# Row-wise first product with PE turns for the first 32 overflow slots of each expert, and a separate hidden buffer for the overflow block

A Trainium2 kernel in raw Bass, reviewed for correctness before it was run.

## The reference

~~~python
import numpy as np
import jax
import jax.numpy as jnp
def _softmax(x, axis=-1):
    return jax.nn.softmax(x, axis=axis)
def _gelu(x):
    return jax.nn.gelu(x, approximate=True)
def _silu(x):
    return jax.nn.silu(x)
def _sigmoid(x):
    return jax.nn.sigmoid(x)
def _layernorm(x, axis=-1, eps=1e-05):
    m = jnp.mean(x, axis=axis, keepdims=True)
    v = jnp.var(x, axis=axis, keepdims=True)
    return (x - m) / jnp.sqrt(v + eps)
def _scatter_add(tgt, idx, src, axis=0):
    return tgt.at[idx].add(src)
def _segment_sum(src, seg, n):
    return jax.ops.segment_sum(src, seg, n)
kernel_name = 'mk_flamingo_gated_d1_seqx_r4_ab3ac4'
def setup_inputs(seed: int=0):
    np.random.seed(seed)
    _w = jnp.asarray
    def _rec_inputs():
        import jax
        import jax.numpy as jnp
        _rk = jax.random.key(seed)
        x = -7.109e-05 + 0.9999 * jax.random.normal(jax.random.fold_in(_rk, 1), (4, 512, 512), jnp.float32)
        _lenS = 512 - jax.random.randint(jax.random.fold_in(_rk, 7), (4,), 0, max(1, 512 // 4) + 1, jnp.int32)
        _lenS2 = 512 - jax.random.randint(jax.random.fold_in(_rk, 8), (4,), 0, max(1, 512 // 4) + 1, jnp.int32)
        _ctx_2048P = jax.random.normal(jax.random.fold_in(_rk, 11), (4, 16, 512), jnp.float32)
        _ctx_2048c = jax.random.dirichlet(jax.random.fold_in(_rk, 511), 0.3 * jnp.ones((16,), jnp.float32), (4, 512))
        _ctx_2048t = jnp.einsum('bsk,bkd->bsd', _ctx_2048c, _ctx_2048P)
        _ctx_2048t = _ctx_2048t * jax.lax.rsqrt(jnp.mean(jnp.square(_ctx_2048t)) + 1e-12) * 0.953939
        ctx_2048 = -3.05549e-07 + 0.0199987 * (_ctx_2048t + 0.3 * jax.random.normal(jax.random.fold_in(_rk, 611), (4, 512, 512), jnp.float32))
        _g = jax.random.normal(jax.random.fold_in(_rk, 9001), (2, 1), jnp.float32)
        _g = jnp.sign(_g) * jnp.maximum(jnp.abs(_g), 1.0) + (_g == 0) * 1.0
        g_xattn = _g[0]
        g_ffn = _g[1]
        return (x, ctx_2048, g_xattn, g_ffn)
    x, ctx_2048, g_xattn, g_ffn = _rec_inputs()
    def _L0_xattn_setup():
        import jax, jax.numpy as jnp
        import numpy as np
        FP8_MAX = 448.0
        ACT_EPS = 0.0001
        W_EPS = 1e-06
        BLK = 128
        def quant_dequant_act_1x128(x):
            E, M, K = x.shape
            xb = x.reshape(E, M, K // BLK, BLK)
            amax = jnp.max(jnp.abs(xb), axis=-1, keepdims=True)
            safe = jnp.maximum(amax, ACT_EPS)
            q = (xb * (FP8_MAX / safe)).astype(jnp.float8_e4m3fn)
            return (q.astype(jnp.float32) * (safe / FP8_MAX)).reshape(E, M, K)
        def quant_dequant_weight_128x128(w):
            E, N, K = w.shape
            wb = w.reshape(E, N // BLK, BLK, K // BLK, BLK)
            amax = jnp.max(jnp.abs(wb), axis=(2, 4), keepdims=True)
            safe = jnp.maximum(amax, W_EPS)
            q = (wb * (FP8_MAX / safe)).astype(jnp.float8_e4m3fn)
            return (q.astype(jnp.float32) * (safe / FP8_MAX)).reshape(E, N, K)
        key = jax.random.key(seed)
        kx, kw = jax.random.split(key)
        E, M, K, N = (8, 1024, 512, 512)
        x = jax.random.normal(kx, (E, M, K), dtype=jnp.float32)
        weight = jax.random.normal(kw, (E, N, K), dtype=jnp.float32) * 0.02
        return {'x': x, 'weight': weight}
    _L0_xattn_all = _L0_xattn_setup()
    _L0_xattn_in = {k: v for k, v in _L0_xattn_all.items() if k in ()}
    del _L0_xattn_all
    def _L0_ffn_setup():
        import jax, jax.numpy as jnp
        import numpy as np
        import math
        D_MODEL = 512
        D_FF = 2048
        NUM_EXPERTS = 8
        TOP_K = 2
        CAPACITY_FACTOR = 1.25
        BATCH, SEQ = (4, 512)
        def _moe_forward(x, Wg, w1, w2):
            B, T, d = x.shape
            S = B * T
            E, K = (NUM_EXPERTS, TOP_K)
            C = math.ceil(CAPACITY_FACTOR * S * K / E)
            xr = x.reshape(S, d)
            probs = jax.nn.softmax(xr @ Wg, axis=-1)
            gate_vals, expert_idx = jax.lax.top_k(probs, K)
            flat_e = expert_idx.reshape(-1)
            oh = jax.nn.one_hot(flat_e, E, dtype=jnp.int32)
            pos = jnp.sum((jnp.cumsum(oh, axis=0) - 1) * oh, axis=1)
            kept = pos < C
            i = jnp.arange(S * K)
            slot = i % K * S + i // K
            sentinel = S * K
            pos_w = jnp.where(kept, pos, C)
            dispatch_mask = jnp.full((E, C), sentinel, dtype=jnp.int32)
            dispatch_mask = dispatch_mask.at[flat_e, pos_w].set(slot.astype(jnp.int32), mode='drop')
            combine_weights = (gate_vals * kept.reshape(S, K)).T
            dispatched = xr[dispatch_mask.reshape(-1) % S].reshape(E, C, d)
            h = jax.nn.relu(jnp.einsum('ecd,edf->ecf', dispatched, w1))
            expert_out = jnp.einsum('ecf,efd->ecd', h, w2)
            rerouted = jnp.zeros((S * K + 1, d), dtype=expert_out.dtype)
            rerouted = rerouted.at[dispatch_mask.reshape(-1)].set(expert_out.reshape(-1, d))
            rerouted = rerouted[:-1].reshape(K, S, d)
            out = jnp.einsum('ks,ksm->sm', combine_weights, rerouted)
            return out.reshape(B, T, d)
        key = jax.random.key(seed)
        k1, k2, k3, k4 = jax.random.split(key, 4)
        x = jax.random.normal(k1, (BATCH, SEQ, D_MODEL), dtype=jnp.float32)
        Wg = jax.random.normal(k2, (D_MODEL, NUM_EXPERTS), dtype=jnp.float32) * 0.02
        w1 = jax.random.normal(k3, (NUM_EXPERTS, D_MODEL, D_FF), dtype=jnp.float32) * 0.02
        w2 = jax.random.normal(k4, (NUM_EXPERTS, D_FF, D_MODEL), dtype=jnp.float32) * 0.02
        return {'x': x, 'Wg': Wg, 'w1': w1, 'w2': w2}
    _L0_ffn_all = _L0_ffn_setup()
    _L0_ffn_in = {k: v for k, v in _L0_ffn_all.items() if k in ('Wg', 'w1', 'w2')}
    del _L0_ffn_all
    return {'x': x, 'ctx_2048': ctx_2048, 'g_xattn': g_xattn, 'g_ffn': g_ffn, 'L0_ffn_Wg': _L0_ffn_in['Wg'], 'L0_ffn_w1': _L0_ffn_in['w1'], 'L0_ffn_w2': _L0_ffn_in['w2']}
def reference(x, ctx_2048, g_xattn, g_ffn, L0_ffn_Wg, L0_ffn_w1, L0_ffn_w2):
    import jax
    import jax.numpy as jnp
    def _L0_xattn_ref(x, weight):
        import jax, jax.numpy as jnp
        import numpy as np
        FP8_MAX = 448.0
        ACT_EPS = 0.0001
        W_EPS = 1e-06
        BLK = 128
        def quant_dequant_act_1x128(x):
            E, M, K = x.shape
            xb = x.reshape(E, M, K // BLK, BLK)
            amax = jnp.max(jnp.abs(xb), axis=-1, keepdims=True)
            safe = jnp.maximum(amax, ACT_EPS)
            q = (xb * (FP8_MAX / safe)).astype(jnp.float8_e4m3fn)
            return (q.astype(jnp.float32) * (safe / FP8_MAX)).reshape(E, M, K)
        def quant_dequant_weight_128x128(w):
            E, N, K = w.shape
            wb = w.reshape(E, N // BLK, BLK, K // BLK, BLK)
            amax = jnp.max(jnp.abs(wb), axis=(2, 4), keepdims=True)
            safe = jnp.maximum(amax, W_EPS)
            q = (wb * (FP8_MAX / safe)).astype(jnp.float8_e4m3fn)
            return (q.astype(jnp.float32) * (safe / FP8_MAX)).reshape(E, N, K)
        xq = quant_dequant_act_1x128(x)
        wq = quant_dequant_weight_128x128(weight)
        return jnp.einsum('emk,enk->emn', xq, wq)
    def _L0_ffn_ref(x, Wg, w1, w2):
        import jax, jax.numpy as jnp
        import numpy as np
        import math
        D_MODEL = 512
        D_FF = 2048
        NUM_EXPERTS = 8
        TOP_K = 2
        CAPACITY_FACTOR = 1.25
        BATCH, SEQ = (4, 512)
        def _moe_forward(x, Wg, w1, w2):
            B, T, d = x.shape
            S = B * T
            E, K = (NUM_EXPERTS, TOP_K)
            C = math.ceil(CAPACITY_FACTOR * S * K / E)
            xr = x.reshape(S, d)
            probs = jax.nn.softmax(xr @ Wg, axis=-1)
            gate_vals, expert_idx = jax.lax.top_k(probs, K)
            flat_e = expert_idx.reshape(-1)
            oh = jax.nn.one_hot(flat_e, E, dtype=jnp.int32)
            pos = jnp.sum((jnp.cumsum(oh, axis=0) - 1) * oh, axis=1)
            kept = pos < C
            i = jnp.arange(S * K)
            slot = i % K * S + i // K
            sentinel = S * K
            pos_w = jnp.where(kept, pos, C)
            dispatch_mask = jnp.full((E, C), sentinel, dtype=jnp.int32)
            dispatch_mask = dispatch_mask.at[flat_e, pos_w].set(slot.astype(jnp.int32), mode='drop')
            combine_weights = (gate_vals * kept.reshape(S, K)).T
            dispatched = xr[dispatch_mask.reshape(-1) % S].reshape(E, C, d)
            h = jax.nn.relu(jnp.einsum('ecd,edf->ecf', dispatched, w1))
            expert_out = jnp.einsum('ecf,efd->ecd', h, w2)
            rerouted = jnp.zeros((S * K + 1, d), dtype=expert_out.dtype)
            rerouted = rerouted.at[dispatch_mask.reshape(-1)].set(expert_out.reshape(-1, d))
            rerouted = rerouted[:-1].reshape(K, S, d)
            out = jnp.einsum('ks,ksm->sm', combine_weights, rerouted)
            return out.reshape(B, T, d)
        return _moe_forward(x, Wg, w1, w2)
    x = x + jnp.tanh(g_xattn[0]) * _L0_xattn_ref(_layernorm(x, axis=-1), ctx_2048)
    x = x + jnp.tanh(g_ffn[0]) * _L0_ffn_ref(_layernorm(x, axis=-1), L0_ffn_Wg, L0_ffn_w1, L0_ffn_w2)
    return x
_drawn_inputs = setup_inputs
def setup_inputs(seed=0):
    import zlib
    import numpy as np
    out = dict(_drawn_inputs(seed))
    spreads = {}
    factors = {}
    for name, (base, spread) in spreads.items():
        noise = np.random.default_rng([zlib.crc32(name.encode()), seed]).standard_normal(out[name].shape)
        drawn = base * np.exp(spread * noise) if base else spread * noise
        out[name] = jnp.asarray(drawn.astype(out[name].dtype))
    for name, factor in factors.items():
        out[name] = (out[name] * factor).astype(out[name].dtype)
    return out
~~~

## The kernel before

This version passed the check below.

Parts that the change does not touch are left out, as marked.

~~~python
from contextlib import ExitStack
import concourse.bass as bass
from concourse import mybir
F32 = mybir.dt.float32
F16 = mybir.dt.float16
I32 = mybir.dt.int32
ALU = mybir.AluOpType
ACT = mybir.ActivationFunctionType
X = mybir.AxisListType.X
P = 128
B, T, D = 4, 512, 512
E, F = 8, 2048
S = B * T
C = 640
MT = T // P
NT = S // P
KD = D // P
NF = F // P
NS = C // P
WIDE = 512
FULL = WIDE // P
REST = C - WIDE
PART = 32
PARTS = REST // PART
ORDER = [0, 1, FULL, 2, 3]
EPS = 1e-5
FP8_MAX = 448.0
ACT_EPS, W_EPS = 1e-4, 1e-6
EXPONENT = 0x7F800000
TOP_MANTISSA = 0x00400000
SNAP = 2.0 ** 20
SNAP_MIN = 1.5 * 2.0 ** 14
W_TOP = 32.0
W_LEAST = 2.0 ** -100
GATE_SCALE = 2.0 ** 14
SKIP = 4096.0
def need(eng, sem, value):
    if not isinstance(value, int) or value > 0:
        eng.wait_ge(sem, value)
def alone(eng, sem):
    eng.sem_inc(sem, 1)
class Chain:
    def __init__(self, eng, sem, base, steps):
        self.eng, self.sem, self.base, self.steps, self.n = eng, sem, base, steps, 0
    def step(self, ins):
        ins.then_inc(self.sem, 1)
        self.n += 1
        self.eng.wait_ge(self.sem, self.base + self.n)
    def end(self):
        assert self.n == self.steps, (self.n, self.steps)
def build(nc, x, ctx_in, g_xattn, g_ffn, wg, w1, w2, out, xsplit):
    with ExitStack() as stack:
        def sb(name, shape, dt):
            return stack.enter_context(nc.sbuf_tensor(name, shape, dt))
        def ps(name, shape, dt):
            return stack.enter_context(nc.psum_tensor(name, shape, dt))
        def sem(name):
            return stack.enter_context(nc.semaphore(name))
        x_t = x.rearrange("b (m p) d -> p (b m) d", p=P)
        ctx_t = ctx_in.rearrange("b (m p) d -> b p m d", p=P)
        out_t = out.rearrange("b (m p) d -> b p m d", p=P)
        out_rows = out.rearrange("b t d -> (b t) d")
        xsplit_t = xsplit.rearrange("(b m p) c -> b p m c", p=P, m=MT)
        w1_t = w1.rearrange("e (k p) f -> e p k f", p=P)
        w2_t = w2.rearrange("e (f p) d -> e p f d", p=P)
        wg_t = wg.rearrange("(k p) e -> p k e", p=P)
        w1_stage = sb("w1_stage", [P, KD, F], F32)
        w2_stage = sb("w2_stage", [P, NF, D], F32)
        w1_split = sb("w1_split", [P, 2, KD, F], F16)
        KB = 256
        region = sb("region", [P, 102 * KB], F32)
        def cut(start_kib, kib, dt=F32):
            piece = region[:, start_kib * KB:(start_kib + kib) * KB]
            return piece if dt == F32 else piece.bitcast(dt)
        w2_split = cut(0, 32, F16).rearrange("p (h f d) -> p h f d", h=2, f=NF)
        hidden = cut(32, 40, F16).rearrange("p (h f c) -> p h f c", h=2, f=NF)
        xT = cut(72, 10, F16).rearrange("p (j c) -> p j c", j=2 * KD)
        x_slots = cut(82, 10, F16).rearrange("p (s c) -> p s c", s=NS)
        acc = cut(92, 10).rearrange("p (s d) -> p s d", s=NS)
        x_all = cut(0, 32).rearrange("p (i d) -> p i d", i=NT)
        xq = cut(32, 8)
        snap = cut(40, 8)
        cq = cut(48, 8)
        xqT = cut(56, 8).rearrange("p (k t) -> p k t", k=KD)
        cqT = cut(64, 8).rearrange("p (k t) -> p k t", k=KD)
        xn = cut(72, 8).rearrange("p (m d) -> p m d", m=MT)
        xn_split = cut(80, 8, F16).rearrange("p (m h d) -> p m h d", m=MT, h=2)
        xnT = cut(88, 8).rearrange("p (k t) -> p k t", k=KD)
        logits, prob, chosen, count_a, count_b, pos = (
            cut(96, 3)[:, j * NT * E:(j + 1) * NT * E].rearrange("p (i e) -> p i e", i=NT) for j in range(6))
        ident32 = cut(99, 1)[:, 0:P]
        gates = cut(100, 2)[0:E, :]
        ident16 = sb("ident16", [P, P], F16)
        before = sb("before", [P, P], F16)
        ones16 = sb("ones16", [P, P], F16)
        lower_e = sb("lower_e", [P, E, E], F32)
        slot_iota = sb("slot_iota", [P, C], F16)
        wg_sb = sb("wg_sb", [P, KD, E], F32)
        gains = sb("gains", [P, 2], F32)
# ... lines 100 to 121 left out
        c_up = sb("c_up", [P, MT * KD], F32)
        chosen16 = sb("chosen16", [P, NT, E], F16)
        loads = sb("loads", [P, E], I32)
        row_a = sb("row_a", [P, NT], F32)
        slots = sb("slots", [P, E, NT], F32)
        marks = sb("marks", [P, E, NT, 3], F16)
        slot_now = sb("slot_now", [P, NT], F32)
        marks_now = sb("marks_now", [P, NT, 3], F16)
        onehot = sb("onehot", [P, 2, C], F16)
        found = sb("found", [P, NS, 3], F32)
        empty = sb("empty", [P, NS], F32)
        row_next = sb("row_next", [P, NS], I32)
        back_next = sb("back_next", [P, NS], I32)
        back_now = sb("back_now", [P, NS], I32)
        gate_next = sb("gate_next", [P, NS], F32)
        gate_now = sb("gate_now", [P, NS], F32)
        gate_rest = sb("gate_rest", [P, 2], F32)
        is_small = sb("is_small", [P, E], F32)
        top1 = sb("top1", [P, NF], F32)
        top2 = sb("top2", [P, KD], F32)
        peak = sb("peak", [P, 2], F32)
        peak_all = sb("peak_all", [P, 2], F32)
        unit = sb("unit", [P, 2], F32)
        w_scale = sb("w_scale", [P, 2], F32)
        w_unscale = sb("w_unscale", [P, 2], F32)
        above = cut(32, 4).rearrange("p (i e f) -> p i e f", i=NT, e=E)
        equal = cut(36, 4).rearrange("p (i e f) -> p i e f", i=NT, e=E)
        mm1 = [ps(f"mm1_{i}", [P, 2, 512], F32) for i in range(2)]
        mm2 = [ps(f"mm2_{i}", [P, D], F32) for i in range(2)]
        marks_ps = ps("marks_ps", [P, 512], F32)
        xT_ps = ps("xT_ps", [P, 2 * KD, P], F16)
        def products(f):
            return mm1[0][:, f % 2, :]
        rest1 = mm1[1][:, 0, :].rearrange("p (f c) -> p f c", f=NF)
        rest2 = mm1[1][:, 1, :]
        turn = [mm1[k // 2][:, k % 2, :] for k in range(KD)]
        prod = [mm2[0][:, :], mm2[1][:, :], xT_ps[:, :, :].rearrange("p j t -> p (j t)").bitcast(F32), marks_ps[:, :]]
        xT_banks = [xT_ps, mm2[0][:, :].bitcast(F16).rearrange("p (j t) -> p j t", j=2 * KD)]
        gates_ps = turn[0][0:E, :]
        logit_ps = turn[1][:, 0:MT * E].rearrange("p (m e) -> p m e", m=MT)
        within_ps = marks_ps[:, 0:NT * E].rearrange("p (i e) -> p i e", i=NT)
        total_ps = mm1[0][:, 0, 0:NT * E].rearrange("p (i e) -> p i e", i=NT)
        found_ps = marks_ps[:, 0:NS * 3].rearrange("p (s c) -> p s c", s=NS)
        names = """x_first x_rest ctx_landed consts_in w1_in0 w1_in1 w1_in2 w1_in3 w2_in0 w2_in1
        w2_in2 w2_in3 rows_out split_out split_free const_base consts tanh_ready
        x_up_ready x_upped c_up_ready c_upped x_rounded ln1 var1 std1_ready centred ctop ctop_all xq_ready cq_ready xT_turned cT_turned xqT_ready
        cqT_ready prod_done prod_read ln2 var2 std2_ready norm_scale xn_ready xn_hi split_ready
        xnT_turned xnT_ready gates_done gates_kept logits_done logits_read route exp_in exp_out chosen_ready counts_done loads_ready
        pool_passed dve_passed pe_passed picked onehot_ready found_done found_read idx_ready
        peak1_in peak1_out peak2_in peak2_out scale1_ready scale2_ready scaling
        peaked now_ready w1_hi w1_lo w2_hi w2_lo mm1_done hidden_hi hidden_done mm2_done combined
        turned_slots sp_passed rest_first rest_more rest_hi rest_lo rest2_done rest2_read rest_sum""".split()
        q = {n: sem(n) for n in names}
        w1_in = [q[f"w1_in{k}"] for k in range(KD)]
        w2_in = [q[f"w2_in{k}"] for k in range(KD)]
        x_got = [sem(f"x_got{s}") for s in range(NS)]
        acc_got = [sem(f"acc_got{s}") for s in range(NS)]
        xT_in = [sem(f"xT_in{s}") for s in range(NS)]
        rows_back = [sem(f"rows_back{s}") for s in range(NS)]
        LN1_STEPS, LN1_HEAD, LN2_STEPS = 19, 2, 7
        FIND_STEPS, SCALE_STEPS = 3, 3
        WF = NF // KD
        block = stack.enter_context(nc.Block())
        @block.sync
        def _(sp):
            sp.dma_start(x_all[:, 0:MT, :], x_t[:, 0:MT, :]).then_inc(q["x_first"], 16)
            sp.dma_start(cq.rearrange("p (m d) -> p m d", m=MT), ctx_t[0]).then_inc(q["ctx_landed"], 16)
            sp.dma_start(x_all[:, MT:NT, :], x_t[:, MT:NT, :]).then_inc(q["x_rest"], 16)
            def load_w1(e, after):
                for k in range(KD):
                    if after is not None:
                        sp.wait_ge(q["w1_lo"], after + k + 1)
                    sp.dma_start(w1_stage[:, k, :], w1_t[e, :, k, :]).then_inc(w1_in[k], 16)
            def load_w2(e, after):
                for k in range(KD):
                    if after is not None:
                        sp.wait_ge(q["w2_lo"], after + WF * (k + 1))
                    sp.dma_start(w2_stage[:, WF * k:WF * (k + 1), :],
# ... lines 200 to 218 left out
            def turn_slots(n):
                sp.wait_ge(q["mm1_done"], n * NF)
                alone(sp, q["sp_passed"])
                for s in range(NS):
                    if s == FULL:
                        sp.wait_ge(q["rest_first"], n)
                        alone(sp, q["sp_passed"])
                        sp.wait_ge(q["rest_more"], n * (PARTS - 1))
                        alone(sp, q["sp_passed"])
                    sp.wait_ge(x_got[s], 16 * n + 16)
                    alone(sp, q["sp_passed"])
                    sp.dma_start_transpose(xT[:, :, s * P:(s + 1) * P], x_slots[:, s, :]).then_inc(xT_in[s], 16)
            sp.wait_ge(x_got[NS - 1], 16)
            with nc.sync.Fori(0, E - 1) as e:
# ... lines 233 to 236 left out
        def _(pool):
            pool.dma_start(wg_sb[:, :, :], wg_t).then_inc(q["consts_in"], 16)
            pool.dma_start(gains[:, 0:1], g_xattn.unsqueeze(0).broadcast_to([P, 1])).then_inc(q["consts_in"], 16)
            pool.dma_start(gains[:, 1:2], g_ffn.unsqueeze(0).broadcast_to([P, 1])).then_inc(q["consts_in"], 16)
            for t, v in ((ident32, 0.0), (ident16, 0.0), (before, 0.0), (ones16, 1.0), (lower_e, 0.0)):
                last = nc.gpsimd.memset(t[:], v)
            last.then_inc(q["const_base"], 1)
            pool.wait_ge(q["const_base"], 1)
            for t in (ident32, ident16):
                nc.gpsimd.affine_select(out=t[:, :], in_=t[:, :], compare_op=ALU.not_equal, fill=1.0, base=0,
                                        pattern=[[-1, P]], channel_multiplier=1)
# ... lines 248 to 283 left out
            def gather_x(n, first=False):
                pool.wait_ge(q["idx_ready"], n + 1)
                if not first:
                    for s in range(NS):
                        pool.wait_ge(xT_in[s], 16 * n)
# ... lines 289 to 328 left out
        def _(pe):
            def turn_inputs(b):
                pe.wait_ge(q["cq_ready"], b + 1)
                for k in range(KD):
                    for m in range(MT):
                        mm = pe.transpose(turn[k][:, m * P:(m + 1) * P], cq[:, (m * KD + k) * P:(m * KD + k + 1) * P],
                                          ident32[:, :])
                    mm.then_inc(q["cT_turned"], 1)
                pe.wait_ge(q["xq_ready"], b + 1)
                for k in range(KD):
                    pe.wait_ge(q["cqT_ready"], b * KD + k + 1)
                    for m in range(MT):
                        mm = pe.transpose(turn[k][:, m * P:(m + 1) * P], xq[:, (m * KD + k) * P:(m * KD + k + 1) * P],
                                          ident32[:, :])
                    mm.then_inc(q["xT_turned"], 1)
                pe.wait_ge(q["xqT_ready"], b * KD + KD)
            def attend(b):
                for m in range(MT):
                    need(pe, q["prod_read"], (b - 1) * MT + m + 1)
                    for k in range(KD):
                        mm = pe.matmul(prod[m], xqT[:, k, m * P:(m + 1) * P], cqT[:, k, :],
                                       start=(k == 0), stop=(k == KD - 1))
                    mm.then_inc(q["prod_done"], 1)
            def turn_logits(b):
                pe.wait_ge(q["gates_kept"], b + 1)
                alone(pe, q["pe_passed"])
                for m in range(MT):
                    mm = pe.transpose(logit_ps[:, m, :], gates[:, m * P:(m + 1) * P], ident32[0:E, 0:E])
                mm.then_inc(q["logits_done"], 1)
            def router(b, first=False):
                pe.wait_ge(q["xn_ready"], b + 1)
                for k in range(KD):
                    for m in range(MT):
                        mm = pe.transpose(turn[k][:, m * P:(m + 1) * P], xn[:, m, k * P:(k + 1) * P], ident32[:, :])
                    mm.then_inc(q["xnT_turned"], 1)
                pe.wait_ge(q["xnT_ready"], b * KD + KD)
                if not first:
                    turn_logits(b - 1)
                for k in range(KD):
                    mm = pe.matmul(gates_ps, wg_sb[:, k, :], xnT[:, k, :], start=(k == 0), stop=(k == KD - 1))
                mm.then_inc(q["gates_done"], 1)
            pe.wait_ge(q["consts"], 1)
            def logits_taken(b):
# ... lines 372 to 389 left out
            flat = chosen16[:, :, :].rearrange("p i e -> p (i e)")
            pe.matmul(marks_ps[:, 0:NT * E], before[:, :], flat, start=True, stop=True)
            pe.matmul(mm1[0][:, 0, 0:NT * E], ones16[:, :], flat, start=True, stop=True).then_inc(q["counts_done"], 1)
            def find(n, i):
                if i == 0:
                    pe.wait_ge(q["found_read"], n + 1)
                pe.wait_ge(q["onehot_ready"], n * NT + i + 1)
                for s in range(NS):
                    mm = pe.matmul(found_ps[:, s, :], onehot[:, i % 2, s * P:(s + 1) * P], marks_now[:, i, :],
                                   start=(i == 0 and s == 0), stop=(i == NT - 1), skip_group_check=True)
                mm.then_inc(q["found_done"], 1)
            def turn_slots(s, into):
                pe.wait_ge(x_got[s], 16)
                if s >= 2:
                    pe.wait_ge(xT_in[s - 2], 16)
                for j in range(2 * KD):
                    mm = pe.transpose(into[:, j, :], x_slots[:, s, j * P:(j + 1) * P], ident16[:, :])
                mm.then_inc(q["turned_slots"], 1)
            for i in range(NT):
                find(0, i)
            for s in range(NS):
                turn_slots(s, xT_banks[s % 2])
            PASSES = ((0, 0), (0, 1), (1, 0))
            def first_rest(c, step=None):
                start = WIDE + PART * c
                for f in range(NF):
                    for k in range(KD):
                        for wh, xh in PASSES:
                            mm = pe.matmul(rest1[:, f, :], w1_split[:, wh, k, f * P:(f + 1) * P],
                                           xT[:, xh * KD + k, bass.ds(start, PART)],
                                           start=(k == 0 and wh + xh == 0), stop=(k == KD - 1 and wh == 1))
                    if step is not None:
                        step(f)
                return mm
            def second(e, s, last, first=0, end=NF, extra=None):
                if first == 0:
                    pe.wait_ge(q["combined"], e * NS + (1 if s < 2 else ORDER.index(s - 2) + 2))
                for f in range(first, end):
                    if s == 0:
                        pe.wait_ge(q["w2_lo"], e * NF + f + 1)
                        pe.wait_ge(q["hidden_done"], e * NF + f + 3)
                    for hh, wh in PASSES:
                        mm = pe.matmul(mm2[s % 2][:, :], hidden[:, hh, f, s * P:(s + 1) * P], w2_split[:, wh, f, :],
                                       start=(f == 0 and hh + wh == 0), stop=(f == NF - 1 and hh == 1))
                if end == NF:
                    mm.then_inc(q["mm2_done"], 1)
            def bump(name):
                pe.matmul(rest2[:, 0:E], ident16[:, :], ones16[:, 0:E], start=True, stop=True).then_inc(q[name], 1)
            def no_rest(e, last):
                pe.wait_ge(q["rest2_read"], e + 1)
                bump("rest_first")
                for c in range(1, PARTS):
                    bump("rest_more")
                bump("rest2_done")
                second(e, 1, last)
            def some_rest(e, last):
                pe.wait_ge(q["rest_lo"], e * PARTS + 1)
                def with_second(f):
                    if f % 2 == 1:
                        second(e, 1, last, f // 2, f // 2 + 1)
                first_rest(0, with_second).then_inc(q["rest_first"], 1)
            def small_rest(e, last):
                pe.wait_ge(q["rest2_read"], e + 1)
                for c in range(1, PARTS):
                    bump("rest_more")
                second(e, 1, last, NF // 2, NF)
                pe.wait_ge(q["rest_lo"], e * PARTS + 2)
                for f in range(0, NF, PARTS):
                    for hh, wh in PASSES:
                        for g in range(PARTS):
                            mm = pe.matmul(rest2[PART * g:PART * (g + 1), :], hidden[:, hh, f + g, WIDE:WIDE + PART],
                                           w2_split[:, wh, f + g, :], start=(f == 0 and hh + wh == 0),
                                           stop=(f + PARTS >= NF and hh == 1))
                mm.then_inc(q["rest2_done"], 1)
            def large_rest(e, last):
                with nc.tensor.Fori(1, PARTS) as c:
                    pe.wait_ge(q["rest_lo"], e * PARTS + c + 1)
                    first_rest(c).then_inc(q["rest_more"], 1)
                second(e, 1, last, NF // 2, NF)
                pe.wait_ge(q["rest2_read"], e + 1)
                pe.wait_ge(q["rest_lo"], e * PARTS + PARTS + 1)
                for f in range(NF):
                    for hh, wh in PASSES:
                        mm = pe.matmul(rest2, hidden[:, hh, f, WIDE:C], w2_split[:, wh, f, :],
                                       start=(f == 0 and hh + wh == 0), stop=(f == NF - 1 and hh == 1))
                mm.then_inc(q["rest2_done"], 1)
            def expert(e, last):
                pe.wait_ge(q["w1_lo"], e * KD + KD)
                for s in range(FULL):
                    pe.wait_ge(xT_in[s], 16 * e + 16)
                for f in range(NF):
                    pe.wait_ge(q["hidden_done"], e * NF + f + 1)
                    for k in range(KD):
                        for wh, xh in PASSES:
                            mm = pe.matmul(products(f), w1_split[:, wh, k, f * P:(f + 1) * P], xT[:, xh * KD + k, 0:WIDE],
                                           start=(k == 0 and wh + xh == 0), stop=(k == KD - 1 and wh == 1))
                    mm.then_inc(q["mm1_done"], 1)
                    if not last:
                        find(e + 1, f)
                    if f == 1:
                        load = pe.value_load(loads[0:1, bass.ds(e, 1)], min_val=0, max_val=S)
                second(e, 0, last)
                pe.wait_ge(xT_in[FULL], 16 * e + 16)
                with pe.If(load <= WIDE):
                    no_rest(e, last)
                with pe.Else():
                    some_rest(e, last)
                    with pe.If(load <= WIDE + PART):
                        small_rest(e, last)
                    with pe.Else():
                        large_rest(e, last)
                second(e, 2, last)
                second(e, 3, last)
            pe.wait_ge(q["loads_ready"], 1)
            with nc.tensor.Fori(0, E - 1) as e:
# ... lines 505 to 507 left out
        def _(act):
            act.sem_inc(q["logits_read"], 1)
            def x_tile(b, m):
                return x_all[:, bass.ds(b * MT + m, 1), :].rearrange("p o d -> p (o d)")
            def split_w1(n, k):
                act.wait_ge(q["scale1_ready"], n + 1)
                nc.scalar.activation(w1_split[:, 0, k, :], w1_stage[:, k, :], ACT.Copy,
                                     scale=w_scale[:, 0:1]).then_inc(q["w1_hi"], 1)
            def copy_turned(b, turned, done, dst):
                for k in range(KD):
                    act.wait_ge(turned, b * KD + k + 1)
                    nc.scalar.activation(dst[:, k, :], turn[k], ACT.Copy).then_inc(done, 1)
            def centre(b):
                act.wait_ge(q["var1"], b + 1)
                nc.scalar.activation(std[:, :], var_eps[:, :], ACT.Sqrt).then_inc(q["std1_ready"], 1)
                for m in range(MT):
# ... lines 524 to 526 left out
            def normalise(b):
                act.wait_ge(q["var2"], b + 1)
                nc.scalar.activation(std_b[:, :], var_eps2[:, :], ACT.Sqrt).then_inc(q["std2_ready"], 1)
                act.wait_ge(q["norm_scale"], b + 1)
                need(act, q["split_ready"], b)
                for m in range(MT):
                    last = nc.scalar.activation(xn[:, m, :], x_tile(b, m), ACT.Identity, bias=shift[:, m:m + 1],
                                                scale=rstd_b[:, m:m + 1])
                last.then_inc(q["xn_ready"], 1)
            def halve(b):
                act.wait_ge(q["split_free"], b + 1)
                act.wait_ge(q["xn_ready"], b + 1)
                nc.scalar.activation(xn_split[:, :, 0, :], xn[:, :, :], ACT.Copy).then_inc(q["xn_hi"], 1)
            def keep_gates(b):
                act.wait_ge(q["gates_done"], b + 1)
                nc.scalar.activation(gates, gates_ps, ACT.Copy).then_inc(q["gates_kept"], 1)
            def keep_logits(b):
                act.wait_ge(q["logits_done"], b + 1)
                nc.scalar.activation(logits[:, bass.ds(b * MT, MT), :], logit_ps, ACT.Copy).then_inc(q["logits_read"], 1)
            def up(b):
                act.wait_ge(q["x_up_ready"], b + 1)
                for j in range(MT * KD):
                    last = nc.scalar.activation(xq[:, j * P:(j + 1) * P], xq[:, j * P:(j + 1) * P], ACT.Copy,
                                                scale=x_up[:, j // KD, j % KD:j % KD + 1])
                last.then_inc(q["x_upped"], 1)
            def down(b):
                act.wait_ge(q["x_rounded"], b + 1)
                for j in range(MT * KD):
                    last = nc.scalar.activation(xq[:, j * P:(j + 1) * P], xq[:, j * P:(j + 1) * P], ACT.Copy,
                                                scale=x_deq[:, j // KD, j % KD:j % KD + 1])
                last.then_inc(q["xq_ready"], 1)
                copy_turned(b, q["xT_turned"], q["xqT_ready"], xqT)
            centre(0)
            up(0)
            act.wait_ge(q["consts_in"], 48)
            nc.scalar.activation(tanhs[:, :], gains[:, :], ACT.Tanh).then_inc(q["tanh_ready"], 1)
            down(0)
# ... lines 564 to 587 left out
            split_w1(0, 1)
            act.wait_ge(q["exp_in"], 1)
            nc.scalar.activation(prob[:, :, :], prob[:, :, :], ACT.Exp).then_inc(q["exp_out"], 1)
            split_w1(0, 2)
            split_w1(0, 3)
            for s in range(NS):
                act.wait_ge(q["turned_slots"], s + 1)
                nc.scalar.activation(xT[:, :, s * P:(s + 1) * P], xT_banks[s % 2][:, :, :],
                                     ACT.Copy).then_inc(xT_in[s], 16)
            def expert(e, last):
                for f in range(NF):
                    act.wait_ge(q["mm1_done"], e * NF + f + 1)
                    nc.scalar.activation(hidden[:, 0, f, 0:WIDE], products(f), ACT.Relu).then_inc(q["hidden_hi"], 1)
                    if f == 0:
                        act.wait_ge(q["scale2_ready"], e + 1)
                    nc.scalar.activation(w2_split[:, 0, f, :], w2_stage[:, f, :], ACT.Copy,
                                         scale=w_scale[:, 1:2]).then_inc(q["w2_hi"], 1)
                for c in range(PARTS):
                    if c == 0:
                        act.wait_ge(q["rest_first"], e + 1)
                    else:
                        act.wait_ge(q["rest_more"], e * (PARTS - 1) + c)
                    act.wait_ge(q["rest_lo"], e * PARTS + c + 1)
                    nc.scalar.activation(hidden[:, 0, :, WIDE + PART * c:WIDE + PART * (c + 1)], rest1,
                                         ACT.Relu).then_inc(q["rest_hi"], 1)
                if not last:
                    for s in range(KD):
                        split_w1(e + 1, s)
            with nc.scalar.Fori(0, E - 1) as e:
                expert(e, False)
            expert(E - 1, True)
        @block.vector
        def _(dve):
            V = nc.vector
            dve.sem_inc(q["hidden_done"], 2)
            dve.sem_inc(q["combined"], 1)
            dve.sem_inc(q["found_read"], 1)
            dve.sem_inc(q["rest_lo"], 1)
            dve.sem_inc(q["rest2_read"], 1)
            def x_tile(b, m):
                return x_all[:, bass.ds(b * MT + m, 1), :].rearrange("p o d -> p (o d)")
            def over(ap, n):
                return ap.unsqueeze(len(ap.shape)).broadcast_to(list(ap.shape) + [n])
            def blocks(ap):
                return ap.rearrange("p (j d) -> p j d", d=P)
            def round_fp8(ch, data, done=None):
                ch.step(V.tensor_scalar(snap.bitcast(I32), data.bitcast(I32), EXPONENT, TOP_MANTISSA,
                                        ALU.bitwise_and, ALU.bitwise_or))
                ch.step(V.tensor_scalar(snap, snap, SNAP, SNAP_MIN, ALU.mult, ALU.max))
                ch.step(V.tensor_tensor(data, data, snap, ALU.add))
                last = V.tensor_tensor(data, data, snap, ALU.subtract)
                if done is None:
                    ch.step(last)
                else:
# ... lines 642 to 694 left out
            def residual(b, context=None):
# ... lines 696 to 709 left out
                V.tensor_scalar(var_eps2[:, :], mv2[:, :, 1], EPS, None, ALU.add).then_inc(q["var2"], 1)
                if context is not None:
                    context_top(context)
                dve.wait_ge(q["std2_ready"], b + 1)
# ... lines 714 to 731 left out
            def peak_w1(n, i):
                if i % (NF // KD) == 0:
                    dve.wait_ge(w1_in[i // (NF // KD)], 16 * n + 16)
                part = w1_stage[:, i // (NF // KD), :].rearrange("p (j f) -> p j f", j=NF // KD)[:, i % (NF // KD), :]
                return V.tensor_reduce(top1[:, i:i + 1], part, X, ALU.max, apply_absolute_value=True)
            def peak_w2(n, k):
                dve.wait_ge(w2_in[k], 16 * n + 16)
                return V.tensor_reduce(top2[:, k:k + 1], w2_stage[:, WF * k:WF * (k + 1), :].rearrange(
                    "p f d -> p (f d)"), X, ALU.max, apply_absolute_value=True)
            def low_w1(n, k):
                dve.wait_ge(q["w1_hi"], n * KD + k + 1)
                V.scalar_tensor_tensor(w1_split[:, 1, k, :], w1_stage[:, k, :], w_scale[:, 0:1], w1_split[:, 0, k, :],
                                       ALU.mult, ALU.subtract).then_inc(q["w1_lo"], 1)
            statistics(0, q["x_first"])
# ... lines 746 to 797 left out
            V.tensor_copy(loads[:, :], src[:, NT - 1, :]).then_inc(q["loads_ready"], 1)
            V.tensor_scalar(is_small[:, :], src[:, NT - 1, :], float(WIDE + PART), None, ALU.is_le)
            ch.step(V.tensor_tensor(dst[:, :, :], src[:, :, :], total_ps, ALU.subtract))
            ch.step(V.tensor_tensor(pos[:, :, :], dst[:, :, :], within_ps, ALU.add))
# ... lines 802 to 816 left out
            def onehot_tile(n, i, free):
                if free is not None:
                    dve.wait_ge(q["found_done"], free)
                V.tensor_scalar(onehot[:, i % 2, :], slot_iota[:, :], slot_now[:, i:i + 1], None,
# ... lines 821 to 843 left out
            def expert(e, last):
                n = e + 1
                if not last:
                    pick(n, e + 4)
                    onehot_tile(n, 0, n * NT - 1)
                for f in range(NF):
                    if not last and f + 1 < NT:
                        onehot_tile(n, f + 1, n * NT + f)
                    dve.wait_ge(q["hidden_hi"], e * NF + f + 1)
                    V.scalar_tensor_tensor(hidden[:, 1, f, 0:WIDE], products(f), 0.0, hidden[:, 0, f, 0:WIDE],
                                           ALU.max, ALU.subtract).then_inc(q["hidden_done"], 1)
                    dve.wait_ge(q["w2_hi"], e * NF + f + 1)
                    V.scalar_tensor_tensor(w2_split[:, 1, f, :], w2_stage[:, f, :], w_scale[:, 1:2],
                                           w2_split[:, 0, f, :], ALU.mult, ALU.subtract).then_inc(q["w2_lo"], 1)
                    if not last:
                        ins = peak_w1(n, f)
                        if f == NF - 1:
                            ins.then_inc(q["peaked"], 1)
                            dve.wait_ge(q["peaked"], e * 2 + 1)
                            w_peak(n, 0)
                def combine(s):
                    dve.wait_ge(q["mm2_done"], e * FULL + s + 1)
                    V.scalar_tensor_tensor(acc[:, s, :], mm2[s % 2][:, :], gate_now[:, s:s + 1], acc[:, s, :],
                                           ALU.mult, ALU.add).then_inc(q["combined"], 1)
                def low_rest(c):
                    dve.wait_ge(q["rest_hi"], e * PARTS + c + 1)
                    piece = slice(WIDE + PART * c, WIDE + PART * (c + 1))
                    V.scalar_tensor_tensor(hidden[:, 1, :, piece], rest1, 0.0, hidden[:, 0, :, piece],
                                           ALU.max, ALU.subtract).then_inc(q["rest_lo"], 1)
                def combine_rest():
                    dve.wait_ge(q["rest2_done"], e + 1)
                    ch = Chain(dve, q["rest_sum"], e * PARTS, PARTS)
                    ch.step(V.scalar_tensor_tensor(acc[:, FULL, :], rest2, gate_rest[:, 1:2], acc[:, FULL, :],
                                                   ALU.mult, ALU.add))
                    for g in range(PARTS):
                        ins = V.scalar_tensor_tensor(acc[0:PART, FULL, :], rest2[PART * g:PART * (g + 1), :],
                                                     gate_rest[0:PART, 0:1], acc[0:PART, FULL, :], ALU.mult, ALU.add)
                        if g < PARTS - 1:
                            ch.step(ins)
                        else:
                            ins.then_inc(q["combined"], 1)
                    ch.end()
                    dve.wait_ge(q["combined"], e * NS + ORDER.index(FULL) + 2)
                    alone(dve, q["rest2_read"])
                for s in range(NS):
                    dve.wait_ge(acc_got[s], 16 * e + 16)
                ch = Chain(dve, q["now_ready"], e * 3, 3)
                V.tensor_copy(back_now[:, :], back_next[:, :])
                ch.step(V.tensor_scalar(gate_now[:, :], gate_next[:, :], w_unscale[:, 0:1], w_unscale[:, 1:2],
                                        ALU.mult, ALU.mult))
                ch.step(V.tensor_tensor(gate_rest[:, 0:1], gate_now[:, FULL:NS], is_small[:, bass.ds(e, 1)], ALU.mult))
                ch.step(V.tensor_tensor(gate_rest[:, 1:2], gate_now[:, FULL:NS], gate_rest[:, 0:1], ALU.subtract))
                ch.end()
                if not last:
                    read_list(n)
                    w_scales(n, 0, (e + 1) * 2 * SCALE_STEPS)
                    peak_w2(n, 0)
                    peak_w2(n, 1)
                combine(0)
                for c in range(PARTS):
                    low_rest(c)
                if not last:
                    peak_w2(n, 2)
                    peak_w2(n, 3).then_inc(q["peaked"], 1)
# ... lines 908 to 910 left out
                combine_rest()
                if not last:
                    low_w1(n, 0)
                    low_w1(n, 1)
                combine(2)
                if not last:
                    w_scales(n, 1, (e + 1) * 2 * SCALE_STEPS + SCALE_STEPS)
                    low_w1(n, 2)
# ... lines 919 to 923 left out
_INS = ["x", "ctx_2048", "g_xattn", "g_ffn", "L0_ffn_Wg", "L0_ffn_w1", "L0_ffn_w2"]
def kernel(**inputs):
# ... lines 926 to 930 left out
    for name in _INS:
        a = np.ascontiguousarray(inputs[name])
        arrays["in_" + name] = a
        args.append(nc.dram_tensor("in_" + name, a.shape, mybir.dt.from_np(a.dtype), kind="ExternalInput").ap())
    args.append(nc.dram_tensor("out_0", (B, T, D), F32, kind="ExternalOutput").ap())
    args.append(nc.dram_tensor("x_split", (S, 2 * D), F16, kind="Internal").ap())
    build(nc, *args)
    return run(nc, [arrays], core_ids=[0]).results[0]["out_0"]
~~~

## The change

The first 32 overflow slots used to stream only 32 columns per matmul through the first product. Here the slots become the stationary operand and the weights stream 512 wide. Four column groups each take a quarter of F, so the bank `rest1_flat` holds slots on partitions. After ReLU and the hi/lo split, eight fp16 transposes into the same bank and an ACT copy restore the F-on-partitions layout. The overflow hidden values move into their own `hidden_rest`, and the large path's second product is tiled by column group as well.

~~~diff
--- before.py
+++ after.py
@@ -72,9 +72,10 @@
         def cut(start_kib, kib, dt=F32):
             piece = region[:, start_kib * KB:(start_kib + kib) * KB]
             return piece if dt == F32 else piece.bitcast(dt)
         w2_split = cut(0, 32, F16).rearrange("p (h f d) -> p h f d", h=2, f=NF)
-        hidden = cut(32, 40, F16).rearrange("p (h f c) -> p h f c", h=2, f=NF)
+        hidden = cut(32, 32, F16).rearrange("p (h f c) -> p h f c", h=2, f=NF)
+        hidden_rest = cut(64, 8, F16).rearrange("p (h r f c) -> p h r f c", h=2, r=PARTS, f=NF)
         xT = cut(72, 10, F16).rearrange("p (j c) -> p j c", j=2 * KD)
         x_slots = cut(82, 10, F16).rearrange("p (s c) -> p s c", s=NS)
         acc = cut(92, 10).rearrange("p (s d) -> p s d", s=NS)
         x_all = cut(0, 32).rearrange("p (i d) -> p i d", i=NT)
@@ -152,8 +153,10 @@
         xT_ps = ps("xT_ps", [P, 2 * KD, P], F16)
         def products(f):
             return mm1[0][:, f % 2, :]
         rest1 = mm1[1][:, 0, :].rearrange("p (f c) -> p f c", f=NF)
+        rest1_flat = mm1[1][:, 0, :]
+        rest_turns = rest1_flat.bitcast(F16).rearrange("p (h j t) -> p h j t", h=2, j=NF // PARTS)
         rest2 = mm1[1][:, 1, :]
         turn = [mm1[k // 2][:, k % 2, :] for k in range(KD)]
         prod = [mm2[0][:, :], mm2[1][:, :], xT_ps[:, :, :].rearrange("p j t -> p (j t)").bitcast(F32), marks_ps[:, :]]
         xT_banks = [xT_ps, mm2[0][:, :].bitcast(F16).rearrange("p (j t) -> p j t", j=2 * KD)]
@@ -169,9 +172,9 @@
         xnT_turned xnT_ready gates_done gates_kept logits_done logits_read route exp_in exp_out chosen_ready counts_done loads_ready
         pool_passed dve_passed pe_passed picked onehot_ready found_done found_read idx_ready
         peak1_in peak1_out peak2_in peak2_out scale1_ready scale2_ready scaling
         peaked now_ready w1_hi w1_lo w2_hi w2_lo mm1_done hidden_hi hidden_done mm2_done combined
-        turned_slots sp_passed rest_first rest_more rest_hi rest_lo rest2_done rest2_read rest_sum""".split()
+        turned_slots sp_passed rest_first rest_turned rest_kept rest_more rest_hi rest_lo rest2_done rest2_read rest_sum""".split()
         q = {n: sem(n) for n in names}
         w1_in = [q[f"w1_in{k}"] for k in range(KD)]
         w2_in = [q[f"w2_in{k}"] for k in range(KD)]
         x_got = [sem(f"x_got{s}") for s in range(NS)]
@@ -409,18 +412,31 @@
                 find(0, i)
             for s in range(NS):
                 turn_slots(s, xT_banks[s % 2])
             PASSES = ((0, 0), (0, 1), (1, 0))
-            def first_rest(c, step=None):
+            def first_rest(c):
                 start = WIDE + PART * c
                 for f in range(NF):
                     for k in range(KD):
                         for wh, xh in PASSES:
                             mm = pe.matmul(rest1[:, f, :], w1_split[:, wh, k, f * P:(f + 1) * P],
                                            xT[:, xh * KD + k, bass.ds(start, PART)],
                                            start=(k == 0 and wh + xh == 0), stop=(k == KD - 1 and wh == 1))
-                    if step is not None:
-                        step(f)
+                return mm
+            def first_rows():
+                wide = F // PARTS
+                for k in range(KD):
+                    for wh, xh in PASSES:
+                        for g in range(PARTS):
+                            mm = pe.matmul(rest1_flat[PART * g:PART * (g + 1), :], xT[:, xh * KD + k, WIDE:WIDE + PART],
+                                           w1_split[:, wh, k, wide * g:wide * (g + 1)],
+                                           start=(k == 0 and wh + xh == 0), stop=(k == KD - 1 and wh == 1))
+                return mm
+            def turn_rows():
+                for hh in range(2):
+                    for j in range(NF // PARTS):
+                        mm = pe.transpose(rest_turns[:, hh, j, :], hidden_rest[:, hh, 0, PARTS * j:PARTS * (j + 1), :].rearrange(
+                            "p f c -> p (f c)"), ident16[:, :])
                 return mm
             def second(e, s, last, first=0, end=NF, extra=None):
                 if first == 0:
                     pe.wait_ge(q["combined"], e * NS + (1 if s < 2 else ORDER.index(s - 2) + 2))
@@ -437,42 +453,47 @@
                 pe.matmul(rest2[:, 0:E], ident16[:, :], ones16[:, 0:E], start=True, stop=True).then_inc(q[name], 1)
             def no_rest(e, last):
                 pe.wait_ge(q["rest2_read"], e + 1)
                 bump("rest_first")
+                bump("rest_turned")
                 for c in range(1, PARTS):
                     bump("rest_more")
                 bump("rest2_done")
                 second(e, 1, last)
             def some_rest(e, last):
                 pe.wait_ge(q["rest_lo"], e * PARTS + 1)
-                def with_second(f):
-                    if f % 2 == 1:
-                        second(e, 1, last, f // 2, f // 2 + 1)
-                first_rest(0, with_second).then_inc(q["rest_first"], 1)
+                first_rows().then_inc(q["rest_first"], 1)
+                second(e, 1, last, 0, NF // 2)
+                pe.wait_ge(q["rest_lo"], e * PARTS + 2)
+                turn_rows().then_inc(q["rest_turned"], 1)
             def small_rest(e, last):
                 pe.wait_ge(q["rest2_read"], e + 1)
                 for c in range(1, PARTS):
                     bump("rest_more")
                 second(e, 1, last, NF // 2, NF)
-                pe.wait_ge(q["rest_lo"], e * PARTS + 2)
-                for f in range(0, NF, PARTS):
+                pe.wait_ge(q["rest_kept"], e + 1)
+                for j in range(NF // PARTS):
                     for hh, wh in PASSES:
                         for g in range(PARTS):
-                            mm = pe.matmul(rest2[PART * g:PART * (g + 1), :], hidden[:, hh, f + g, WIDE:WIDE + PART],
-                                           w2_split[:, wh, f + g, :], start=(f == 0 and hh + wh == 0),
-                                           stop=(f + PARTS >= NF and hh == 1))
+                            f = g * (NF // PARTS) + j
+                            mm = pe.matmul(rest2[PART * g:PART * (g + 1), :], hidden_rest[:, hh, 0, f, :],
+                                           w2_split[:, wh, f, :], start=(j == 0 and hh + wh == 0),
+                                           stop=(j == NF // PARTS - 1 and hh == 1))
                 mm.then_inc(q["rest2_done"], 1)
             def large_rest(e, last):
+                pe.wait_ge(q["rest_kept"], e + 1)
                 with nc.tensor.Fori(1, PARTS) as c:
                     pe.wait_ge(q["rest_lo"], e * PARTS + c + 1)
                     first_rest(c).then_inc(q["rest_more"], 1)
                 second(e, 1, last, NF // 2, NF)
                 pe.wait_ge(q["rest2_read"], e + 1)
                 pe.wait_ge(q["rest_lo"], e * PARTS + PARTS + 1)
                 for f in range(NF):
                     for hh, wh in PASSES:
-                        mm = pe.matmul(rest2, hidden[:, hh, f, WIDE:C], w2_split[:, wh, f, :],
-                                       start=(f == 0 and hh + wh == 0), stop=(f == NF - 1 and hh == 1))
+                        for c in range(PARTS):
+                            mm = pe.matmul(rest2[PART * c:PART * (c + 1), :], hidden_rest[:, hh, c, f, :],
+                                           w2_split[:, wh, f, :], start=(f == 0 and hh + wh == 0),
+                                           stop=(f == NF - 1 and hh == 1))
                 mm.then_inc(q["rest2_done"], 1)
             def expert(e, last):
                 pe.wait_ge(q["w1_lo"], e * KD + KD)
                 for s in range(FULL):
@@ -607,10 +628,18 @@
                         act.wait_ge(q["rest_first"], e + 1)
                     else:
                         act.wait_ge(q["rest_more"], e * (PARTS - 1) + c)
                     act.wait_ge(q["rest_lo"], e * PARTS + c + 1)
-                    nc.scalar.activation(hidden[:, 0, :, WIDE + PART * c:WIDE + PART * (c + 1)], rest1,
+                    nc.scalar.activation(hidden_rest[:, 0, c, :, :], rest1,
                                          ACT.Relu).then_inc(q["rest_hi"], 1)
+                    if c == 0:
+                        act.wait_ge(q["rest_turned"], e + 1)
+                        act.wait_ge(q["rest_lo"], e * PARTS + 2)
+                        for hh in range(2):
+                            ins = nc.scalar.activation(
+                                hidden_rest[:, hh, 0, :, :].rearrange("p (g j) c -> p g j c", g=PARTS),
+                                rest_turns[:, hh, :, :].rearrange("p j (g c) -> p g j c", g=PARTS), ACT.Copy)
+                        ins.then_inc(q["rest_kept"], 1)
                 if not last:
                     for s in range(KD):
                         split_w1(e + 1, s)
             with nc.scalar.Fori(0, E - 1) as e:
@@ -866,10 +895,9 @@
                     V.scalar_tensor_tensor(acc[:, s, :], mm2[s % 2][:, :], gate_now[:, s:s + 1], acc[:, s, :],
                                            ALU.mult, ALU.add).then_inc(q["combined"], 1)
                 def low_rest(c):
                     dve.wait_ge(q["rest_hi"], e * PARTS + c + 1)
-                    piece = slice(WIDE + PART * c, WIDE + PART * (c + 1))
-                    V.scalar_tensor_tensor(hidden[:, 1, :, piece], rest1, 0.0, hidden[:, 0, :, piece],
+                    V.scalar_tensor_tensor(hidden_rest[:, 1, c, :, :], rest1, 0.0, hidden_rest[:, 0, c, :, :],
                                            ALU.max, ALU.subtract).then_inc(q["rest_lo"], 1)
                 def combine_rest():
                     dve.wait_ge(q["rest2_done"], e + 1)
                     ch = Chain(dve, q["rest_sum"], e * PARTS, PARTS)
~~~

## The check

The check is the build for the chip, then a run in the instruction-level simulator with its race detector on. The run must end, and the outputs must be finite and agree with the reference within bounds. The ways it can end:

A. it passes
B. a data race: two accesses to the same memory (SBUF, PSUM or DRAM) that nothing orders, a PSUM bank conflict among them
C. a semaphore race: a wait that different increments can meet, or an increment or clear that is not ordered with a wait and can change what the wait sees
D. deadlock or hang: instructions wait on each other for ever, whether the build finds the cycle, the simulator stops, or the run times out
E. NaN or inf turns up in an output or on the way
F. wrong values: finite, but they differ from the reference by more than the check allows
G. a read of memory that was never written or still holds another tile's data, or an access out of bounds
H. the build refuses the kernel: no space, an operand or instruction that the hardware rules do not allow, or a check of the builder such as low-precision accumulation
I. the chip stops the program with an error

## The review, before the run

**Layout.** `first_rows` puts F = 512g + col on partitions 32g..32g+31. `turn_rows` takes 128-column block j, so `rest_turns[p, hh, j, 32g+c]` holds F = 512g + 128j + p. That is `f = 4g + j`, which matches the copy's `p g j c` view and `f = g * (NF // PARTS) + j`. The quadrants are summed in `combine_rest` as before. Safe.

**Space.** `hidden` is 2·16·512·2 B = 32 KiB and `hidden_rest` is 2·4·16·32·2 B = 8 KiB. Together they fill the old 40 KiB exactly. `rest_turns` is 1024 fp16, one bank, the same form as `xT_banks`.

**Accumulation.** In `first_rows` and the new large loop, each group g or c owns one 32-partition quadrant. `start` therefore clears only its own bits. The old `small_rest` already used this pattern.

**`rest1` order.**
- `first_rows` waits for `rest_lo >= 4e+1`, which covers all reads of the previous expert.
- `turn_rows` waits for `4e+2`, after DVE's `low_rest(0)`.
- The ACT copy waits for `rest_turned` and `rest_lo >= 4e+2`.
- `large_rest` waits for `rest_kept` before `first_rest(1)` overwrites the bank.
- No PSUM overlap is found.

**`hidden_rest` order.** PE's reads of expert e-1 precede `rest_first` of e, which gates the first ACT write. DVE's lo write follows `rest_hi`. The second-product reads wait for `rest_kept`, and in the large path also for `4e+5`. Safe.

**Counts.** `rest_first`, `rest_turned` and `rest_kept` rise once per expert on every branch, and `rest_more` three times. ACT needs `low_rest(0)`, which DVE reaches after `combine(0)`. No cycle is found.

**Least trusted: what ACT and DVE read on branches where PE computes nothing.** ACT and DVE do not branch on the load. They run every rest step for every expert and rely on stale bank contents being harmless. Previously `rest1` always held ordinary fp32 values, so stale reads stayed finite. Now the bank is read under two dtypes.

*No overflow.* `no_rest` only does `bump("rest_turned")`, and the bump writes `rest2`. ACT still copies `rest_turns`, the fp16 view of whatever the bank holds.
- For expert 0 that is the router's fp32 transposes in `turn[2]`. After a large expert it is the fp32 sums of the last part.
- The low half of each fp32 word is mantissa bits. About 1 in 32 has fp16 exponent 31, which is NaN or inf.
- Over 128·512 words that is about two thousand bad values written to `hidden_rest`.
- The loads sum to 4096 over 8 experts, so at least one expert has load ≤ 512 and takes this branch.

*Small overflow.* After `turn_rows` the bank holds fp16 pairs, and ACT parts c = 1..3 read `rest1` as fp32.
- A finite fp16 pair cannot form an fp32 NaN. But a high half ≥ 8 has exponent field ≥ 18, so the fp32 field is ≥ 144 and the value ≥ 2^17.
- With weights scaled towards `W_TOP = 32`, hidden values well above 8 are ordinary.
- ReLU into fp16 then gives inf, and `max(x, 0) - hi` gives -inf in the lo half.
- A no-overflow expert that follows a small one does the same in its c = 0 step.

So whichever branch preceded it, the guaranteed no-overflow expert meets a mismatched view. None of this garbage reaches the result. Each path reads only parts it has rewritten, so the final output should still agree. The outcome depends on the simulator rejecting non-finite values in an instruction's operands or result, not only in the output. If it tolerates dead NaNs, the kernel passes.

**Numerics on live paths.** The same three hi/lo passes run, and the fp16 transposes move values without rounding. Safe.

Chances: A 0.24, B 0.04, C 0.02, D 0.02, E 0.60, F 0.03, G 0.02, H 0.03, I 0.00

Forecast: E

## The result

The version produced NaN or inf.

~~~text
NonfiniteError: region has 16280 nonfinite elements, 24.84130859375%
~~~

## The repair

A later version passed the same check. Against the failing version:

~~~diff
--- before.py
+++ after.py
@@ -149,19 +149,19 @@
         equal = cut(36, 4).rearrange("p (i e f) -> p i e f", i=NT, e=E)
         mm1 = [ps(f"mm1_{i}", [P, 2, 512], F32) for i in range(2)]
         mm2 = [ps(f"mm2_{i}", [P, D], F32) for i in range(2)]
         marks_ps = ps("marks_ps", [P, 512], F32)
         xT_ps = ps("xT_ps", [P, 2 * KD, P], F16)
         def products(f):
             return mm1[0][:, f % 2, :]
         rest1 = mm1[1][:, 0, :].rearrange("p (f c) -> p f c", f=NF)
         rest1_flat = mm1[1][:, 0, :]
-        rest_turns = rest1_flat.bitcast(F16).rearrange("p (h j t) -> p h j t", h=2, j=NF // PARTS)
+        rest_turns = xT_ps[:, :, :].rearrange("p (h j) t -> p h j t", h=2)
         rest2 = mm1[1][:, 1, :]
         turn = [mm1[k // 2][:, k % 2, :] for k in range(KD)]
         prod = [mm2[0][:, :], mm2[1][:, :], xT_ps[:, :, :].rearrange("p j t -> p (j t)").bitcast(F32), marks_ps[:, :]]
         xT_banks = [xT_ps, mm2[0][:, :].bitcast(F16).rearrange("p (j t) -> p j t", j=2 * KD)]
         gates_ps = turn[0][0:E, :]
         logit_ps = turn[1][:, 0:MT * E].rearrange("p (m e) -> p m e", m=MT)
         within_ps = marks_ps[:, 0:NT * E].rearrange("p (i e) -> p i e", i=NT)
         total_ps = mm1[0][:, 0, 0:NT * E].rearrange("p (i e) -> p i e", i=NT)
         found_ps = marks_ps[:, 0:NS * 3].rearrange("p (s c) -> p s c", s=NS)
@@ -474,19 +474,18 @@
                 for j in range(NF // PARTS):
                     for hh, wh in PASSES:
                         for g in range(PARTS):
                             f = g * (NF // PARTS) + j
                             mm = pe.matmul(rest2[PART * g:PART * (g + 1), :], hidden_rest[:, hh, 0, f, :],
                                            w2_split[:, wh, f, :], start=(j == 0 and hh + wh == 0),
                                            stop=(j == NF // PARTS - 1 and hh == 1))
                 mm.then_inc(q["rest2_done"], 1)
             def large_rest(e, last):
-                pe.wait_ge(q["rest_kept"], e + 1)
                 with nc.tensor.Fori(1, PARTS) as c:
                     pe.wait_ge(q["rest_lo"], e * PARTS + c + 1)
                     first_rest(c).then_inc(q["rest_more"], 1)
                 second(e, 1, last, NF // 2, NF)
                 pe.wait_ge(q["rest2_read"], e + 1)
                 pe.wait_ge(q["rest_lo"], e * PARTS + PARTS + 1)
                 for f in range(NF):
                     for hh, wh in PASSES:
                         for c in range(PARTS):
~~~

## Which parts matter

Each of these was run through the same check:

- only the part of the repair at lines 158 to 158 (from `rest_turns = rest1_flat.bitcast(F16).rearrange("p (h j t) -> p h j t",`) of the failing version: passed the check
- only the part of the repair at lines 483 to 483 (from `pe.wait_ge(q["rest_kept"], e + 1)`) of the failing version: produced NaN or inf, as before

## Why

The fault is the line that puts the fp16 turn output in the bank of `rest1`:

`rest_turns = rest1_flat.bitcast(F16).rearrange("p (h j t) -> p h j t", h=2, j=NF // PARTS)`

It is harmful because ACT and DVE do not branch on the load. For every expert ACT runs all `PARTS` trips of the rest loop, plus the copy out of `rest_turns`. PE skips some of the writes those steps expect, and only bumps the semaphores. On such steps ACT reads whatever the bank still holds. In the version before, the bank was read under one dtype only, and the stale values were finite. Now it is written and read both as fp32 and as fp16.

The message allows the step to be narrowed. 16280 elements at 24.84130859375% means a view of 65536 elements. That is 128 partitions × 512, the size of one `hidden_rest[:, hh, c, :, :]`, though other pieces of `region`, such as `acc[:, s, :]`, have that size too.

**fp32 contents read as fp16** (`no_rest`, where only `bump("rest_turned")` runs). For fp32 values of ordinary size, only the low half of a word can have fp16 exponent 31, about one in 32 if its bits are evenly spread. One ACT copy would hold about 1024 bad elements, or 1.6%. That is far from the message.

**fp16 contents read as fp32** (`small_rest`). The order is:
- `turn_rows` leaves fp16 values in the bank: the ReLU'd high parts in words 0 to 255 of each partition, the low parts in words 256 to 511.
- `small_rest` writes nothing more there and bumps `rest_more` three times.
- ACT then runs its ReLU of `rest1` with c = 1, reading fp16 pairs as fp32.

The upper fp16 of a pair supplies the fp32 sign and exponent. From about 7.5 upward the word exceeds the fp16 range, so the output is inf. Zeros, and the small low parts, stay finite. If nearly every positive hidden value is above 7.5, about half of the high-part words overflow, which is a quarter of the view. The count agrees: 16280 of 32768 is 49.7%. A no-overflow expert's c = 0 step after a small expert would read the same contents, but the small expert's own c = 1 step runs before it.

**The repair.** `rest_turns = xT_ps[:, :, :].rearrange("p (h j) t -> p h j t", h=2)` gives the turn its own bank. After `turn_slots` has filled `xT_ps` with fp16 transposes, only fp16 is written there. `rest1` holds only fp32 again. Stale reads still happen, but each is under the dtype of the last write and finite. This line alone passed the check. It cures the mismatch and does not merely hide the message.

The removed `pe.wait_ge(q["rest_kept"], e + 1)` in `large_rest` has nothing to do with the NaN or inf. Its removal alone still failed. It guarded the bank against `first_rest` while ACT copied from it, and with separate banks that guard is not needed. The later reads of `hidden_rest` remain ordered by `pe.wait_ge(q["rest_lo"], e * PARTS + PARTS + 1)`. Without the new bank, its removal would leave the copy and `first_rest` unordered. No run shows that, since the NaN or inf came up there too.

The evidence does not settle which expert tripped the check, nor whether the tool looked at ACT's output or DVE's input. The loads are not printed, and the message names no instruction.

## On a chip

By the code, the bad values land in parts of `hidden_rest` that PE does not read on that branch and that are rewritten before PE reads them. The result on a chip should therefore be unharmed, and only the checker objects. This rests on the code alone; it was not run on a chip.

## The review in hindsight

The forecast was right. The deciding step was to ask "what ACT and DVE read on branches where PE computes nothing", and to notice that the bank "is read under two dtypes". The review also said that the outcome depended on the simulator rejecting dead non-finite values, and it did reject them.

What the review left open is which of the two mechanisms would be met first. It closed on "the guaranteed no-overflow expert meets a mismatched view", which is sound, since that is the case the loads guarantee, and for expert 0 or after a large expert it estimated "about two thousand bad values" over both copies of fp32 mantissa bits. The reported 24.84% of a 65536-element view does not fit that. It fits the review's other case, fp16 pairs read as fp32 and rounded to inf.

That case was named with nearly the right threshold but given no count. Multiplying it out (half of the words hold high parts; take half of those as positive and above the threshold) would have predicted about a quarter of the view.

## What to carry to other kernels

When a buffer starts to be used under a second dtype, list every reader that runs unconditionally and ask what the bytes are on the branches where the writer is skipped. Stale data that was harmless under one dtype can be NaN or inf under another, and the simulator rejected it here even though the code shows it dead. Here, moving the fp16 turns to a bank that had last been filled with fp16 passed the check. Turn the percentage in a nonfinite message into an element count: it gives the size of the view, which narrows the candidates and can tell competing mechanisms apart.
